# Attention inner loop regrouped from whole query pairs to 512-column half tiles: softmax exponent, high/low split, context matmuls, their slots, banks, counts and schedule

A Trainium2 kernel in raw Bass, reviewed for correctness before it was run.

## The reference

~~~python
import numpy as np
import jax
import jax.numpy as jnp
def _softmax(x, axis=-1):
    return jax.nn.softmax(x, axis=axis)
def _gelu(x):
    return jax.nn.gelu(x, approximate=True)
def _silu(x):
    return jax.nn.silu(x)
def _sigmoid(x):
    return jax.nn.sigmoid(x)
def _layernorm(x, axis=-1, eps=1e-05):
    m = jnp.mean(x, axis=axis, keepdims=True)
    v = jnp.var(x, axis=axis, keepdims=True)
    return (x - m) / jnp.sqrt(v + eps)
def _scatter_add(tgt, idx, src, axis=0):
    return tgt.at[idx].add(src)
def _segment_sum(src, seg, n):
    return jax.ops.segment_sum(src, seg, n)
kernel_name = 'mk_seq_preln_d1_jaxref_r4_43890f'
def setup_inputs(seed: int=0):
    np.random.seed(seed)
    _w = jnp.asarray
    def _L0_attn_setup():
        import jax, jax.numpy as jnp
        import numpy as np
        HEADS = 32
        key = jax.random.key(seed)
        ks = jax.random.split(key, 5)
        H = 1024
        B, S = (2, 512)
        w_scale = 1.0 / np.sqrt(H)
        return {'x': jax.random.normal(ks[0], (B, S, H), dtype=jnp.float32), 'attn_qkvw': jax.random.normal(ks[1], (H, 3 * H), dtype=jnp.float32) * w_scale, 'attn_qkvb': jax.random.normal(ks[2], (3 * H,), dtype=jnp.float32) * 0.02, 'attn_ow': jax.random.normal(ks[3], (H, H), dtype=jnp.float32) * w_scale, 'attn_ob': jax.random.normal(ks[4], (H,), dtype=jnp.float32) * 0.02}
    _L0_attn_in = _L0_attn_setup()
    def _L0_ffn_setup():
        import jax, jax.numpy as jnp
        import numpy as np
        D = 1024
        F = 2752
        B, S = (4, 512)
        key = jax.random.key(seed)
        k_x, k_g, k_u, k_d = jax.random.split(key, 4)
        scale = 0.02
        return {'x': jax.random.normal(k_x, (B, S, D), dtype=jnp.float32), 'W_gate': jax.random.normal(k_g, (F, D), dtype=jnp.float32) * scale, 'W_up': jax.random.normal(k_u, (F, D), dtype=jnp.float32) * scale, 'W_down': jax.random.normal(k_d, (D, F), dtype=jnp.float32) * scale}
    _L0_ffn_in = _L0_ffn_setup()
    _d = {'L0_attn_x': _L0_attn_in['x'], 'L0_attn_attn_qkvw': _L0_attn_in['attn_qkvw'], 'L0_attn_attn_qkvb': _L0_attn_in['attn_qkvb'], 'L0_attn_attn_ow': _L0_attn_in['attn_ow'], 'L0_attn_attn_ob': _L0_attn_in['attn_ob'], 'L0_ffn_W_gate': _L0_ffn_in['W_gate'], 'L0_ffn_W_up': _L0_ffn_in['W_up'], 'L0_ffn_W_down': _L0_ffn_in['W_down']}
    _x0 = _d['L0_attn_x']
    _d['L0_attn_x'] = jax.random.normal(jax.random.fold_in(jax.random.key(seed), 1), (2, 1024, 1024), dtype=_x0.dtype)
    del _x0
    return _d
def reference(L0_attn_x, L0_attn_attn_qkvw, L0_attn_attn_qkvb, L0_attn_attn_ow, L0_attn_attn_ob, L0_ffn_W_gate, L0_ffn_W_up, L0_ffn_W_down):
    def _L0_attn_ref(x, attn_qkvw, attn_qkvb, attn_ow, attn_ob):
        import jax, jax.numpy as jnp
        import numpy as np
        HEADS = 32
        B, S, H = x.shape
        hd = H // HEADS
        scale = 1.0 / np.sqrt(hd)
        qkv = x @ attn_qkvw + attn_qkvb
        qkv = qkv.reshape(B, S, 3, HEADS, hd)
        q = jnp.transpose(qkv[:, :, 0], (0, 2, 1, 3))
        k = jnp.transpose(qkv[:, :, 1], (0, 2, 1, 3))
        v = jnp.transpose(qkv[:, :, 2], (0, 2, 1, 3))
        scores = jnp.einsum('bhqd,bhkd->bhqk', q, k) * scale
        probs = jax.nn.softmax(scores, axis=-1)
        ctx = jnp.einsum('bhqk,bhkd->bhqd', probs, v)
        ctx = jnp.transpose(ctx, (0, 2, 1, 3)).reshape(B, S, H)
        return ctx @ attn_ow + attn_ob
    def _L0_ffn_ref(x, W_gate, W_up, W_down):
        import jax, jax.numpy as jnp
        import numpy as np
        D = 1024
        F = 2752
        B, S = (4, 512)
        out_shape = x.shape[:-1] + (W_down.shape[0],)
        xt = x.reshape(-1, x.shape[-1])
        up = xt @ W_up.T
        gate = jax.nn.silu(xt @ W_gate.T)
        y = gate * up @ W_down.T
        return y.reshape(out_shape)
    x = L0_attn_x
    x = x + _L0_attn_ref(_layernorm(x, axis=-1), L0_attn_attn_qkvw, L0_attn_attn_qkvb, L0_attn_attn_ow, L0_attn_attn_ob)
    x = x + _L0_ffn_ref(_layernorm(x, axis=-1), L0_ffn_W_gate, L0_ffn_W_up, L0_ffn_W_down)
    return x
_drawn_inputs = setup_inputs
def setup_inputs(seed=0):
    import zlib
    import numpy as np
    out = dict(_drawn_inputs(seed))
    spreads = {}
    factors = {'L0_attn_attn_qkvb': 2.756, 'L0_attn_attn_ob': 2.815}
    for name, (base, spread) in spreads.items():
        noise = np.random.default_rng([zlib.crc32(name.encode()), seed]).standard_normal(out[name].shape)
        drawn = base * np.exp(spread * noise) if base else spread * noise
        out[name] = jnp.asarray(drawn.astype(out[name].dtype))
    for name, factor in factors.items():
        out[name] = (out[name] * factor).astype(out[name].dtype)
    return out
~~~

## The kernel before

This version passed the check below.

Parts that the change does not touch are left out, as marked.

~~~python
import concourse.bass as bass
from concourse import mybir
from contextlib import ExitStack
B, S, H, HEADS, HD, F = 2, 1024, 1024, 32, 32, 2752
P = 128
KT = H // P
TT = S // P
NF = (F + P - 1) // P
FL = F - (NF - 1) * P
GH = 8
NG = HEADS // GH
ALL = B * HEADS
VW = 66
NPU = 3
LAG = 1
PAIRS = ALL * TT
MOVED = 20
LEAD = 48
PACE = 3
AHEAD = 11
EPS = 1e-5
SCALE = HD ** -0.5
POOL_PL = (1, 4, 6)
NU = NF - 1
CH = NF // 2
DP = TT // 2 * B
AHEAD_G = 5
RING = 7
NW = 3 * NG
FIRST = [(0,), (1,), (2, 3), (4, 5), (6, 7)]
PARTS = [[(0, 0)], [(1, 1), (0, 1), (0, 0)], [(1, 1), (0, 1)], [(0, 1), (0, 0)], [(1, 1), (0, 1), (0, 0), (1, 0)], [(1, 0)], [(1, 1)]]
TAKEN = [0, 2, 4, 6, 8, 10, 11, 11, 11]
TAKEN_4 = [0, 2, 4, 6, 7, 9, 11, 11, 11]
PLACE = [(0, 1, 2, 3, 4, 5, 6), (1, 2, 4)]
WHOLE = (0, 3, 5, 6)
def schedule():
# ... lines 37 to 42 left out
    follow = {}
    def due():
        clock[0] += 1
        for d in later:
            d[0] -= 1
        for d in [d for d in later if d[0] <= 0]:
            later.remove(d)
            step(*d[1])
            for units, s in follow.get(d[1][0], lambda *a: ())(*d[1][1:]):
                defer(units, *s)
    def until(*s):
        while s not in made:
            due()
# ... lines 56 to 325 left out
    rest, pend, sums, parts = [], [], [], []
    def context(j, t, half):
        if t == 0 and half == 0:
            while ("v", j // GH, TT - 1, KT - 1) not in made:
# ... lines 330 to 333 left out
            step("u", j, half)
            if half == 1:
                defer(2, "ust", j)
                if j % 4 == 3:
                    sums.append(j // 4)
    def inverse(c):
        until("ust", 4 * c + 3)
        step("zin", c)
        defer(6 if c < B * KT - 1 else 4, "zinv", c)
    last = 2 * PAIRS
    current = None
    for u in range(last):
        j, t, half = u // 16, u // 2 % TT, u % 2
        if u % 16 == 0:
            load_stack(j + 2)
        if u % 34 == 20 and u < 34 * TT:
            step("sload", u // 34)
            for h in range(2):
                defer(8 + 8 * h, "sstat", u // 34, h)
        if u == 34 * TT + 8:
# ... lines 354 to 360 left out
                defer(16 + 16 * n, "xbo", n)
        if sums and u % 4 == 2:
            c = sums.pop(0)
            inverse(c)
            parts += [(u + 9, c, 0), (u + 40, c, 1)]
        if parts and u >= parts[0][0]:
            _, c, h = parts.pop(0)
            until("rst", c)
            defer(1, "cin", c, h)
        if half == 0:
            if t == 0:
                until("mst", j)
            step("p", j, t)
            rest.append((j, t))
            if len(rest) > 1:
                pend.append(rest.pop(0))
                step("pl", *pend[-1])
            current = pend.pop(0) if len(pend) > LAG else None
        n = u + 2 * AHEAD
        if n < last:
            scores(n // 16, n // 2 % TT, n % 2)
        due()
        if current:
            context(*current, half)
        fill((u + 1) / 2)
    while rest:
        pend.append(rest.pop(0))
        step("pl", *pend[-1])
    while pend:
        j, t = pend.pop(0)
        for half in range(2):
            context(j, t, half)
            due()
    c = sums.pop(0)
    inverse(c)
    for h in range(2):
        defer(7 + h, "cin", c, h)
    run(bg)
    run(project(1))
    while later:
        due()
    feed_forward(step)
# ... lines 403 to 521 left out
def of_qk(c, what, half):
    return (c * 2 + what) * 2 + half + 1
def of_tile(j, t, half):
    return (j * TT + t) * 2 + half + 1
def of_split(i):
    return 4 * (i + 1)
def of_weights_of(i):
# ... lines 529 to 563 left out
def of_combined(m):
    q, f = divmod(m, CH)
    return sum(CH * (len(p) - 1) for p in PARTS[:q]) + (f + 1) * (len(PARTS[q]) - 1)
def of_y_part(block, j):
    return {"x": j, "z": DP + 2 * j, "u": DP + 2 * j + 1, "y": 3 * DP + j}[block] + 1
def of_pair_hi(n, i):
    return 4 * (i + 1) if n == 2 else 16 + 6 * (i + 1)
def of_pair(n, i):
    return 4 * (i + 1) if n == 2 else 16 + 8 * (i + 1)
def of_pair_tile(j, t):
    return j * TT + t + 1
def on_pool(n):
    return n % TT in POOL_PL and n // TT < ALL - 1
def pool_lows(n):
    heads = min(n // TT, ALL - 1)
    return heads * len(POOL_PL) + (sum(m < n % TT for m in POOL_PL) if heads < ALL - 1 else 0)
class Line:
    def __init__(self, engine, sems):
        self.engine, self.sems, self.passed = engine, sems, {}
    def wait_ge(self, name, n):
        if n > self.passed.get(name, 0):
            self.passed[name] = n
            self.engine.wait_ge(self.sems[name], n)
SEMS = ["d_const", "d_idt", "d_w", "g_wh", "a_wh", "v_wl", "p_tr", "a_xh", "v_xl", "v_st", "v_var", "a_sd", "v_rq", "v_n", "d_s", "v_ss",
        "p_v", "a_vh", "v_vl", "p_qk", "a_qh", "v_ql", "d_stg0", "d_stg1", "d_st0", "d_st1", "d_st2",
# ... lines 589 to 592 left out
        "p_g", "a_x", "v_po", "a_sl", "v_h", "g_hs", "v_ms", "g_t", "a_th", "v_tl", "a_sh", "v_sl", "a_dx", "v_dp", "g_y", "d_out", "p_y", "v_one", "g_one"] + [f"d_x{t}" for t in range(4)] + [f"d_t{i}" for i in range(CH)] + [f"d_a{q}" for q in range(7)]
SEMS += [f"d_wo{half}{n}" for half in range(2) for n in range(2)]
SEMS += ["d_wk0", "d_wk1", "d_ws0", "d_ws1", "d_bk"] + [f"d_b{q}" for q in range(7)] + [f"d_h{i}" for i in range(3)] + [f"d_yi{i}" for i in range(4)] + [f"d_n{t}" for t in range(TT)]
def program(nc, x, wqkv, bqkv, wo, bo, wgu, wt, wd, ident, out):
    f32, f32r = mybir.dt.float32, mybir.dt.float32r
    ALU, ACT, AX = mybir.AluOpType, mybir.ActivationFunctionType, mybir.AxisListType
    ctx = ExitStack()
    with ctx:
        s = {name: ctx.enter_context(nc.semaphore(name)) for name in SEMS}
        pp = ctx.enter_context(nc.psum_tensor("pp", [P, 2, 512], f32))
        ps = [pp[:, 0, :], pp[:, 1, :]] + [ctx.enter_context(nc.psum_tensor(f"ps{i}", [P, 512], f32)) for i in range(2, 8)]
        def sb(name, shape, dt=f32):
            return ctx.enter_context(nc.sbuf_tensor(name, shape, dt))
        base = -(-nc.sbuf_base // 32) * 32
        xh = sb("xh", [P, KT, S], f32r)
        xl = sb("xl", [P, KT, S], f32r)
        idt = sb("idt", [P, P])
        bqkv_c = sb("bqkv_c", [P, 3 * KT])
        mv = sb("mv", [P, 4, TT, 2])
        st6 = sb("st6", [P, TT, 12])
# ... lines 613 to 617 left out
        zone = nc.sbuf_base + (base - nc.sbuf_base) % 1024
        def at(name, kb, shape, dt=f32, start=None):
            return nc.alloc_sbuf_tensor_at(name, shape, dt, offset=(zone if start is None else start) + int(1024 * kb))
        wh = at("wh", 0, [P, 2, KT, 256], f32r)
        wl = at("wl", 16, [P, 2, KT, 256], f32r)
        wraw = at("wraw", 32, [P, KT, 256])
        stg = [at(f"stg{i}", 40 + 4 * i, [P, 2, 512], f32r) for i in range(2)]
        qst = [at(f"qst{i}", 48 + 8 * i, [P, S], f32r) for i in range(3)]
        kst = [at(f"kst{i}", 52 + 8 * i, [P, S], f32r) for i in range(3)]
        pu = [at(f"pu{i}", 72 + 8 * i, [P, 2, 512]) for i in range(NPU)]
        pl = [at(f"pl{i}", 72 + 8 * i, [P, 2, 512], f32r) for i in range(NPU)]
        phs = [at(f"ph{i}", (76, 84, 149, 32)[i], [P, 2, 512], f32r) for i in range(NPU + 1)]
        def ph_of(j, t):
            i = (of_pair_tile(j, t) - 1) % NPU
            return phs[i + (i == NPU - 1 and j >= MOVED)]
        uu = [at(f"uu{i}", 92 + 4 * i, [65, S]) for i in range(2)]
        mh = at("mh", 100, [TT, 2, P], f32r)
        ml = at("ml", 101, [TT, 2, P], f32r)
        vt = [at(f"vt{i}", (102, 118.5)[i], [P, TT, GH, VW], f32r) for i in range(2)]
        ca, cb, cr = ([at(f"{n}{i}", (135, 72)[i] + k, [P, 512]) for i in range(2)] for n, k in (("ca", 0), ("cb", 2), ("cr", 4)))
        ch, cl = ([at(f"{n}{i}", (135, 72)[i] + k, [P, 512], f32r) for i in range(2)] for n, k in (("ch", 2), ("cl", 4)))
        ln_x = [at(f"ln_x{i}", 80 + 4 * i, [P, H]) for i in range(4)]
        ln_n = [at(f"ln_n{i}", (40, 44, 120, 124)[i], [P, H]) for i in range(4)]
        ln_s = at("ln_s", 141, [P, H])
# ... lines 642 to 676 left out
        def internal(name, shape):
            return nc.dram_tensor(name, shape, f32, kind="Internal").ap()
# ... lines 679 to 689 left out
        plan = schedule()
        def halves(half):
            return slice(512 * half, 512 * half + 512)
        def tile_of(t):
            return slice(P * t, P * t + P)
        def tile_at(m):
# ... lines 696 to 730 left out
        def pe_program(e):
            pe = Line(e, s)
            freed = {}
            def claim(bank, name, n):
# ... lines 735 to 737 left out
                return ps[bank]
            def product3(dst, ah, al, bh, bl, k, last):
                e.matmul(dst, ah, bh, start=(k == 0), stop=False)
                e.matmul(dst, al, bh, start=False, stop=False)
                return e.matmul(dst, ah, bl, start=False, stop=last)
            for step in plan:
                what, *at_ = step
                if what == "tr":
# ... lines 746 to 751 left out
                        src = ln_n[t % 4]
                        if t >= 2:
                            pe.wait_ge("v_xl", of_tr(n, t - 2, g))
                    else:
                        bk_t, src = tr_bank(n, t, g), turn[n][t]
                        if t >= 2:
                            pe.wait_ge("a_e", of_pair_hi(n, t // 2 - 1))
                            pe.wait_ge("v_e", of_pair(n, t // 2 - 1))
                        elif n == 2:
                            pe.wait_ge("a_p", PAIRS)
                            pe.wait_ge("v_mx", of_tile(ALL - 1, TT - 1, 1))
                            pe.wait_ge("v_ml", ALL)
                            if 2 * t in freed:
                                pe.wait_ge(*freed[2 * t])
                                pe.wait_ge(*freed[2 * t + 1])
                        else:
                            pe.wait_ge("a_u", 2 * ALL)
                            pe.wait_ge("v_o", of_o(B * TT - 1, 1))
                    pe.wait_ge("d_idt", 16)
# ... lines 771 to 774 left out
                elif what == "v":
# ... lines 776 to 781 left out
                    if g == 0 and t == 0 and k % 2 == 0:
                        pe.wait_ge("v_wl", k // 2 + 1)
                    z, w = tile_of(t), 3 * g % 2
                    i = product3(bk[:, 0:256], xh[:, k, z], xl[:, k, z], wh[:, w, k, :], wl[:, w, k, :], k, k == KT - 1)
# ... lines 786 to 798 left out
                elif what == "a":
# ... lines 800 to 802 left out
                    bk_a = claim(bank_of[step], "v_mx", of_tile(j, t, half))
                    e.matmul(bk_a[:, :], qst[j % 3][:, tile_of(t)], kst[j % 3][:, halves(half)],
                             start=True, stop=True).then_inc(s["p_a"], 1)
                elif what == "mrow":
                    j, = at_
                    pe.wait_ge("v_mm", j + 1)
                    bk_a = claim(bank_of[step], "v_ml", j + 1)
                    e.transpose(bk_a[0:TT, 0:P], mm[:, j % 2, :], idt[:, :]).then_inc(s["p_m"], 1)
                elif what == "p":
                    j, t = at_
                    if t == 0:
                        pe.wait_ge(f"d_m{j % 2}", 32 * (j // 2 + 1))
                    pe.wait_ge("a_p", of_pair_tile(j, t) - 1)
                    e.matmul(pp[:, 0, :], kst[j % 3][:, tile_of(t)], qst[j % 3][:, halves(0)], start=True, stop=True)
                    e.matmul(pp[:, 1, :], kst[j % 3][:, tile_of(t)], qst[j % 3][:, halves(1)],
                             start=True, stop=True).then_inc(s["p_st"], 1)
                elif what == "ctx":
                    j, t, half = at_
                    n = of_pair_tile(j, t)
                    bk_c = ps[4 + half]
                    vv = vt[j // GH % 2][:, t, j % GH, 0:65]
                    if t == 0:
                        pe.wait_ge("a_u", 2 * (j - 1) + half + 1)
                        pe.wait_ge("v_vl", of_v(j // GH, TT - 1))
                        pe.wait_ge("v_one", 2)
                    pe.wait_ge("a_ph", n)
                    e.matmul(bk_c[0:65, :], vv, ph_of(j, t)[:, half, :], start=(t == 0), stop=False)
                    if on_pool(n - 1):
                        pe.wait_ge("g_pl", pool_lows(n))
                    else:
                        pe.wait_ge("v_pl", n - pool_lows(n))
                    e.matmul(bk_c[0:65, :], vv, pl[(n - 1) % NPU][:, half, :], start=False, stop=(t == TT - 1)).then_inc(s["p_pv"], 1)
                elif what == "o":
                    n, half, k = at_
                    sl, z = n % 3, halves(half)
                    if k == 0:
                        pe.wait_ge(f"d_ct{sl}", 32 * (n // 3 + 1))
                        bk = claim(bank_of["o", n, half], "v_o", of_o(n, half))
                    pe.wait_ge(f"d_wo{half}{k // 4}", 64)
                    i = product3(bk[:, :], ct[sl][:, 0, k, :], ct[sl][:, 1, k, :], xh[:, k, z], xl[:, k, z], k, k == KT - 1)
                    if k == KT - 1:
# ... lines 844 to 890 left out
        def act_program(e):
            act = Line(e, s)
            for what, *at_ in plan:
# ... lines 894 to 902 left out
                elif what == "whi" and at_[0] < 2:
                    i, n = at_
                    act.wait_ge("d_w", 16 * (i + 1))
                    e.activation(wh[:, i, 2 * n:2 * n + 2], wraw[:, 2 * n:2 * n + 2, :], ACT.Copy).then_inc(s["a_wh"], 1)
                elif what == "trh":
                    n, t, g = at_
# ... lines 909 to 914 left out
                    act.wait_ge("p_tr", of_tr(n, t, g))
                    e.activation(xh[:, 4 * g:4 * g + 4, tile_of(t)], bk[:, :].rearrange("p (k c) -> p k c", k=4), ACT.Copy).then_inc(s["a_xh"], 1)
                elif what == "vh":
                    g, t = at_
                    act.wait_ge("p_v", of_v(g, t))
                    if g >= 2:
                        act.wait_ge("p_pv", of_tile(GH * (g - 1) - 1, TT - 1, 1))
                    else:
                        act.wait_ge("p_tr", of_tr(0, TT - 1, 1) if g else 0)
                    src = ps[bank_of["v", g, t]][:, 0:256].rearrange("p (h d) -> p h d", d=HD)
                    e.activation(vt[g % 2][:, t, :, 0:HD], src, ACT.Copy).then_inc(s["a_vh"], 1)
                elif what == "qh":
                    c, kind, half = at_
                    n = of_qk(c, kind, half)
                    sl = (n - 1) % 2
                    act.wait_ge("p_qk", n)
                    act.wait_ge("d_const", 16)
                    act.wait_ge("p_tr", of_tr(c // KT, TT - 1, 1))
                    act.wait_ge(f"d_stg{sl}", 32 * ((n - 1) // 2))
                    bias = bqkv_c[:, KT * kind + c % KT:KT * kind + c % KT + 1]
                    e.activation(stg[sl][:, 0, :], ps[bank_of["qk", c, kind, half]][:, :], ACT.Identity, bias=bias).then_inc(s["a_qh"], 1)
                elif what == "ones":
                    act.wait_ge("v_n", of_norm(0, TT - 1))
                elif what == "p":
                    j, t = at_
                    n = of_pair_tile(j, t)
                    sl = (n - 1) % NPU
                    act.wait_ge("p_st", n)
                    act.wait_ge("p_pv", 2 * (n - NPU))
                    e.activation(pu[sl][:, :, :], pp[:, :, :], ACT.Exp, scale=SCALE).then_inc(s["a_p"], 1)
                    if j >= MOVED:
                        act.wait_ge("v_wl", of_split(NW - 1))
                    act.wait_ge("a_p", n)
                    e.activation(ph_of(j, t)[:, :, :], pu[sl][:, :, :], ACT.Copy).then_inc(s["a_ph"], 1)
                elif what == "u":
                    j, half = at_
                    act.wait_ge("p_pv", of_tile(j, TT - 1, half))
                    act.wait_ge(f"d_u{j % 2}", 48 * (j // 2))
                    e.activation(uu[j % 2][:, halves(half)], ps[4 + half][0:65, :], ACT.Copy).then_inc(s["a_u"], 1)
                elif what == "ch":
                    c, half = at_
                    n = of_part(c, half)
                    i = int(n == 2 * B * KT)
# ... lines 958 to 963 left out
                elif what == "ohi":
                    i, = at_
                    act.wait_ge("d_o", 16 * (i + 1))
                    act.wait_ge("d_os", 32 * i)
                    e.activation(ohi[:, :, :], oraw[:, :, :], ACT.Copy).then_inc(s["a_oh"], 1)
                elif what == "e":
                    n, i = at_
# ... lines 971 to 975 left out
                    for q, m, g in moves:
                        act.wait_ge("p_tr", of_tr(n, 2 * i + m, g))
                        src = tr_bank(n, m, g)[:, :].rearrange("p (k c) -> p k c", k=4)
                        to = eh[WHOLE.index(q)][:, :, :] if n == 3 and q in (5, 6) else part[q]
                        e.activation(to, src, ACT.Copy).then_inc(s["a_e"], 1)
                    if n == 3:
                        for k, q in enumerate((0, 3)):
                            act.wait_ge("v_e", of_pair(n, i) - 7)
                            e.activation(eh[k][:, :, :], part[q], ACT.Copy).then_inc(s["a_e"], 1)
                elif what == "bhi":
                    b, m = at_
# ... lines 987 to 993 left out
                    for i in range(2):
                        z = slice(2 * i, 2 * i + 2)
                        e.activation(bh[q][:, z, :], block_raw(b, m)[:, z, :], ACT.Copy).then_inc(s["a_bh"], 1)
                elif what == "gsp":
                    u, q = at_
# ... lines 999 to 1003 left out
                    if n < RING:
                        act.wait_ge("p_o", of_o(B * TT - (3, 1)[n > 4], 1))
                    e.activation(gh[n % RING][:, :, :], gu_operand(u, q), ACT.Copy).then_inc(s["a_gh"], 1)
                elif what == "g":
                    u, q = at_
# ... lines 1009 to 1042 left out
        def dve_program(e):
# ... lines 1044 to 1060 left out
            for what, *at_ in plan:
# ... lines 1062 to 1102 left out
                elif what == "nnorm":
# ... lines 1104 to 1107 left out
                    e.tensor_scalar(src[:, :], src[:, :], mv[:, n, r, 0:1], rq[:, n, r:r + 1],
                                    ALU.subtract, ALU.mult).then_inc(s["v_n"], 1)
                elif what == "trl":
                    n, t, g = at_
                    bk = ps[bank_of["tr", n, t, g]] if n == 1 else ps[2 * (t % 2) + g]
                    dve.wait_ge("a_xh", of_tr(n, t, g))
                    z, k = tile_of(t), slice(4 * g, 4 * g + 4)
                    e.tensor_tensor(xl[:, k, z], bk[:, :].rearrange("p (k c) -> p k c", k=4), xh[:, k, z], ALU.subtract).then_inc(s["v_xl"], 1)
                elif what == "wlo":
                    i, n = at_
                    sl, z = i % 2, slice(2 * n, 2 * n + 2)
                    dve.wait_ge(*of_wh(i, n))
                    e.tensor_tensor(wl[:, sl, z], wraw[:, z, :], wh[:, sl, z], ALU.subtract).then_inc(s["v_wl"], 1)
                elif what == "vl":
                    g, t = at_
                    dve.wait_ge("a_vh", of_v(g, t))
                    src = ps[bank_of["v", g, t]][:, 0:256].rearrange("p (h d) -> p h d", d=HD)
                    hi, lo = vt[g % 2][:, t, :, 0:HD], vt[g % 2][:, t, :, HD:2 * HD]
                    e.tensor_tensor(lo, src, hi, ALU.subtract).then_inc(s["v_vl"], 1)
                elif what == "ql":
                    c, kind, half = at_
# ... lines 1129 to 1132 left out
                    e.scalar_tensor_tensor(stg[sl][:, 1, :], ps[bank_of["qk", c, kind, half]][:, :], bias, stg[sl][:, 0, :],
                                           ALU.add, ALU.subtract).then_inc(s["v_ql"], 1)
                elif what == "ones":
                    dve.wait_ge("p_tr", of_tr(0, TT - 1, 1))
                    for i in range(2):
                        e.memset(vt[i][:, :, :, 64:65].bitcast(f32), 1.0).then_inc(s["v_one"], 1)
                elif what == "a":
                    j, t, half = at_
                    dve.wait_ge("p_a", of_tile(j, t, half))
                    e.reduce_max(mx[:, j % 2, t, half:half + 1], ps[bank_of["a", j, t, half]][:, :], AX.X).then_inc(s["v_mx"], 1)
                elif what == "mm":
                    j, = at_
                    dve.wait_ge("v_mx", of_tile(j, TT - 1, 1))
                    e.reduce_max(mm[:, j % 2, :], mx[:, j % 2, :, :], AX.X).then_inc(s["v_mm"], 1)
                elif what == "mrow":
                    j, = at_
                    bk = ps[bank_of["mrow", j]]
                    dve.wait_ge("p_m", j + 1)
                    dve.wait_ge(f"d_m{j % 2}", 32 * (j // 2))
                    e.tensor_copy(mh[:, j % 2, :], bk[0:TT, 0:P]).then_inc(s["v_mh"], 1)
                    dve.wait_ge("v_mh", j + 1)
                    e.tensor_tensor(ml[:, j % 2, :], bk[0:TT, 0:P], mh[:, j % 2, :], ALU.subtract).then_inc(s["v_ml"], 1)
                elif what == "pl":
                    j, t = at_
                    n = of_pair_tile(j, t)
                    sl = (n - 1) % NPU
                    if not on_pool(n - 1):
                        dve.wait_ge("a_ph", n)
                        e.tensor_tensor(pl[sl][:, :, :], pu[sl][:, :, :], ph_of(j, t)[:, :, :], ALU.subtract).then_inc(s["v_pl"], 1)
                elif what == "zinv":
                    c, = at_
                    dve.wait_ge(f"d_z{c % 2}", 16 * (c // 2 + 1))
                    e.reciprocal(zt[c % 2][:, :], zt[c % 2][:, :]).then_inc(s["v_r"], 1)
                elif what == "cdiv":
                    c, half = at_
                    if c == B * KT - 1:
                        dve.wait_ge(f"d_c{half}", 96 if half else 96 * of_part(c, half))
                        e.tensor_tensor(ca[half][:, :], ca[half][:, :], cb[half][:, :], ALU.add).then_inc(s["v_cs"], 1)
                        dve.wait_ge("v_cs", 2 * half + 1)
                        e.tensor_tensor(ca[half][:, :], ca[half][:, :], cr[half][:, :], ALU.mult).then_inc(s["v_cs"], 1)
                elif what == "cl":
# ... lines 1174 to 1177 left out
                    bias = bqkv_c[:, 2 * KT + c % KT:2 * KT + c % KT + 1]
                    e.scalar_tensor_tensor(cl[i][:, :], ca[i][:, :], bias, ch[i][:, :], ALU.add, ALU.subtract).then_inc(s["v_cl"], 1)
                elif what == "olo":
                    i, = at_
                    dve.wait_ge("a_oh", i + 1)
                    e.tensor_tensor(olo[:, :, :], oraw[:, :, :], ohi[:, :, :], ALU.subtract).then_inc(s["v_ol"], 1)
                elif what == "osum":
                    n, half = at_
                    z = halves(half)
                    dve.wait_ge("p_o", of_o(n, half))
                    dve.wait_ge("g_xr", n + 1)
                    e.tensor_tensor(xr[n % 3][:, z], ps[bank_of["o", n, half]][:, :], xr[n % 3][:, z], ALU.add).then_inc(s["v_o"], 1)
                elif what == "e":
                    n, i = at_
# ... lines 1192 to 1196 left out
                    dve.wait_ge("a_e", copied + 3)
                    e.tensor_tensor(part[3], b12, part[0], ALU.subtract).then_inc(s["v_e"], 1)
                    dve.wait_ge("a_e", copied + 4)
                    e.tensor_tensor(part[2], b22, part[2], ALU.subtract).then_inc(s["v_e"], 1)
                    dve.wait_ge("v_e", first + 1)
                    e.tensor_tensor(part[1], b22, part[3], ALU.subtract).then_inc(s["v_e"], 1)
                    dve.wait_ge("v_e", first + 3)
                    e.scalar_tensor_tensor(part[4], b21, -1.0, part[1], ALU.mult, ALU.add).then_inc(s["v_e"], 1)
                    if n == 3:
                        e.tensor_tensor(el[2][:, :, :], b21, eh[2][:, :, :], ALU.subtract).then_inc(s["v_e"], 1)
                        e.tensor_tensor(el[3][:, :, :], b22, eh[3][:, :, :], ALU.subtract).then_inc(s["v_e"], 1)
                        for k, q in enumerate((0, 3)):
                            dve.wait_ge("a_e", copied + 5 + k)
                            e.tensor_tensor(el[k][:, :, :], part[q], eh[k][:, :, :], ALU.subtract).then_inc(s["v_e"], 1)
                elif what == "blo":
                    b, m = at_
                    q = PLACE[b][m]
                    for i in range(2):
                        z = slice(2 * i, 2 * i + 2)
                        dve.wait_ge("a_bh", of_block(b, m) - 1 + i)
                        e.tensor_tensor(bl[q][:, z, :], block_raw(b, m)[:, z, :], bh[q][:, z, :], ALU.subtract).then_inc(s["v_bl"], 1)
                elif what == "gsp":
                    u, q = at_
# ... lines 1220 to 1272 left out
                elif what == "hsp":
                    v, = at_
                    dve.wait_ge("a_sh", v + 1)
                    e.tensor_tensor(sl_[v % 3][:, :, :], sraw[v % 3][:, :, :], sh[v % 3][:, :, :], ALU.subtract).then_inc(s["v_sl"], 1)
                elif what == "tsp":
                    m, = at_
                    a = m % (2 * CH)
                    dve.wait_ge("a_th", m + 1)
                    e.tensor_tensor(tl[a][:, :], traw[a][:, :], th[a][:, :], ALU.subtract).then_inc(s["v_tl"], 1)
                elif what == "y":
                    v, = at_
# ... lines 1284 to 1307 left out
        def pool_program(e):
# ... lines 1309 to 1314 left out
            for what, *at_ in plan:
                if what == "whi" and at_[0] >= 2:
                    i, n = at_
                    sl, z = i % 2, slice(2 * n, 2 * n + 2)
                    pool.wait_ge("d_w", 16 * (i + 1))
                    pool.wait_ge(*of_kept(i - 2))
                    g, kind = divmod(i - 2, 3)
                    if kind == 0:
                        pool.wait_ge("p_v", of_v(g, TT - 1))
                    else:
                        pool.wait_ge("p_qk", of_qk(2 * g + 1, kind - 1, 1))
                    e.tensor_scalar(wh[:, sl, z], wraw[:, z, :], 1.0, 0.0, ALU.mult, ALU.add).then_inc(s["g_wh"], 1)
                elif what == "pl":
                    j, t = at_
                    n = of_pair_tile(j, t)
                    sl = (n - 1) % NPU
                    if on_pool(n - 1):
                        pool.wait_ge("a_ph", n)
                        e.tensor_tensor(pl[sl][:, :, :], pu[sl][:, :, :], ph_of(j, t)[:, :, :], ALU.subtract).then_inc(s["g_pl"], 1)
                elif what == "cdiv":
                    c, half = at_
                    n = of_part(c, half)
                    if n < 2 * B * KT - 1:
                        pool.wait_ge("d_c0", 96 * n)
                        e.tensor_tensor(ca[0][:, :], ca[0][:, :], cb[0][:, :], ALU.add).then_inc(s["g_cs"], 1)
                        pool.wait_ge("g_cs", 2 * n - 1)
                        e.tensor_tensor(ca[0][:, :], ca[0][:, :], cr[0][:, :], ALU.mult).then_inc(s["g_cs"], 1)
                elif what == "xbo":
# ... lines 1343 to 1346 left out
                elif what == "gs":
                    u, = at_
                    if u % NF < NU:
# ... lines 1350 to 1359 left out
                        pool.wait_ge("g_s", of_weights(u, 0))
                        e.tensor_tensor(a21, a11, a21, ALU.subtract).then_inc(s["g_s"], 1)
                        e.tensor_tensor(s1, s0, a11, ALU.subtract).then_inc(s["g_s"], 1)
                elif what == "gs4":
                    u, = at_
                    s1 = gs[u % 2][1][:, :, :]
                    pool.wait_ge("g_s", of_weights(u, 2))
                    pool.wait_ge("v_gl", of_operand(u, 1))
                    e.tensor_tensor(s1, graw[u % 2][:, 0, 4:8, :], s1, ALU.subtract).then_inc(s["g_s"], 1)
                elif what == "hs":
                    g, = at_
# ... lines 1371 to 1379 left out
                    e.tensor_tensor(s1, z0, z1, ALU.add).then_inc(s["g_hs"], 1)
                    e.tensor_tensor(s3, y0, z0, ALU.subtract).then_inc(s["g_hs"], 1)
                    pool.wait_ge("g_hs", 4 * g + 1)
                    e.tensor_tensor(s2, s1, y0, ALU.subtract).then_inc(s["g_hs"], 1)
                    pool.wait_ge("g_hs", 4 * g + 3)
                    e.tensor_tensor(s4, y1, s2, ALU.subtract).then_inc(s["g_hs"], 1)
                elif what == "tadd":
                    m, = at_
# ... lines 1388 to 1402 left out
        def sp_program(e):
# ... lines 1404 to 1407 left out
            for what, *at_ in plan:
# ... lines 1409 to 1420 left out
                elif what == "nload":
                    n, t = at_
                    if n == 1:
                        if t in (3, 4):
                            sp.wait_ge(f"d_stg{t - 3}", 32 * (of_qk(KT - 1, 1, 1) // 2))
                        elif t > 4:
                            sp.wait_ge("p_tr", of_tr(1, t - 5, 1))
                        elif t == 2:
                            sp.wait_ge("v_ss", TT)
                        elif t == 1:
                            sp.wait_ge("p_pv", of_tile(MOVED - 1, TT - 1, 1))
                        src = x[1, tile_of(t), :]
                    else:
                        if t >= 2:
                            sp.wait_ge("p_tr", of_tr(n, t - 2, 1))
                        elif n == 3:
                            sp.wait_ge("p_tr", of_tr(2, TT - 2 + t, 1))
                        else:
                            sp.wait_ge("d_cs", 32 * of_part(B * KT - 1, 1))
                            sp.wait_ge("p_st", PAIRS)
                            sp.wait_ge("p_a", of_tile(ALL - 1, TT - 1, 1))
                            sp.wait_ge("p_pv", of_tile(ALL - 1, TT - 1, 1))
                            for i in range(2):
                                sp.wait_ge(f"d_u{i}", 48 * ALL // 2)
                                sp.wait_ge(f"d_m{i}", 32 * ALL // 2)
                        r = tile_at(t) + TT * (n - 2)
                        if n == 2:
                            sp.wait_ge(f"d_ys{r % 3}", 16 * (r // 3 + 1))
                        else:
                            for i in range(3):
                                sp.wait_ge(f"d_ys{i}", 16 * len(range(i, B * TT, 3)))
                        src = y_d[n - 2, tile_of(tile_at(t)), :]
                    copy(turn[n][t][:, :], src, f"d_n{t}")
                elif what == "wload":
                    i, = at_
                    sp.wait_ge("v_wl", of_split(i - 1) if i else 0)
                    g, kind = divmod(i % NW, 3)
                    copy(wraw[:, :, :], wqkv[(2, 0, 1)[kind], g], "d_w")
                elif what == "wst":
                    i, n = at_
                    z = slice(2 * n, 2 * n + 2)
                    sp.wait_ge("v_wl", i * 4 + n + 1)
                    for part, src in enumerate((wh, wl)):
                        copy(w_d[part, i, :, z, :], src[:, i % 2, z], f"d_wk{i % 2}")
                elif what == "wpair":
                    i, n = at_
                    z = slice(2 * n, 2 * n + 2)
                    sp.wait_ge(*of_kept(i - NW))
                    sp.wait_ge(*of_kept(NW - 2 + i % 2))
                    g, kind = divmod(i - 2, 3)
                    if kind == 0:
# ... lines 1472 to 1479 left out
                    sl = (n - 1) % 2
                    sp.wait_ge("v_ql", n)
                    for part in range(2):
                        copy((q_d, k_d)[kind][part, tile_of(c), halves(half)], stg[sl][:, part, :], f"d_stg{sl}")
                elif what == "stack":
                    j, = at_
                    m = of_qk(j // 4, 1, 1)
                    sp.wait_ge("d_stg0", 32 * (m // 2))
                    sp.wait_ge("d_stg1", 32 * (m // 2))
                    sp.wait_ge("p_st", of_pair_tile(j - 3, TT - 1) if j >= 3 else 0)
                    rows = slice(HD * j, HD * j + HD)
                    for r, (qp, kp) in enumerate(((0, 0), (0, 1), (1, 0))):
                        copy(qst[j % 3][HD * r:HD * r + HD, :], q_d[qp, rows, :], f"d_st{j % 3}")
                        copy(kst[j % 3][HD * r:HD * r + HD, :], k_d[kp, rows, :], f"d_st{j % 3}")
                    if j >= 3:
                        sp.wait_ge("g_one", 9)
                        copy(qst[j % 3][96:98, :], qst[j % 3][98:100, :], f"d_st{j % 3}")
                elif what == "mst":
                    j, = at_
# ... lines 1499 to 1517 left out
                elif what == "cin":
# ... lines 1519 to 1522 left out
                    if i:
                        sp.wait_ge("p_pv", of_tile(ALL - 1, TT - 1, 1))
                    else:
                        sp.wait_ge("d_cs", 32 * (n - 1))
# ... lines 1527 to 1697 left out
def kernel(L0_attn_x, L0_attn_attn_qkvw, L0_attn_attn_qkvb, L0_attn_attn_ow, L0_attn_attn_ob,
# ... lines 1699 to 1719 left out
    args = [nc.dram_tensor(f"in_{n}", a.shape, mybir.dt.from_np(a.dtype), kind="ExternalInput").ap() for n, a in arrays.items()]
    args.append(nc.dram_tensor("out_0", (B, S, H), mybir.dt.float32, kind="ExternalOutput").ap())
# ... lines 1722 to 1725 left out
~~~

## The change

The change processes each key tile of a head in two separate 512-query halves. Scores alternate between PSUM banks 0 and 1, and five small `pu`/`ph`/`pl` slots replace the three wide ones and the spare `ph` regions. ScalarE evaluates Exp twice from PSUM, once in fp32 and once rounded to float32r, so the high part no longer needs a copy that waits on the first result. Semaphore counts, Pool's share of the low parts and the context lag are restated per half tile.

~~~diff
--- before.py
+++ after.py
@@ -10,18 +10,16 @@
 GH = 8
 NG = HEADS // GH
 ALL = B * HEADS
 VW = 66
-NPU = 3
-LAG = 1
-PAIRS = ALL * TT
-MOVED = 20
+NPU = 5
+LAG = 3
 LEAD = 48
 PACE = 3
 AHEAD = 11
 EPS = 1e-5
 SCALE = HD ** -0.5
-POOL_PL = (1, 4, 6)
+POOL_PL = (1, 4, 7, 10, 13)
 NU = NF - 1
 CH = NF // 2
 DP = TT // 2 * B
 AHEAD_G = 5
@@ -339,10 +337,9 @@
     def inverse(c):
         until("ust", 4 * c + 3)
         step("zin", c)
         defer(6 if c < B * KT - 1 else 4, "zinv", c)
-    last = 2 * PAIRS
-    current = None
+    last = 2 * ALL * TT
     for u in range(last):
         j, t, half = u // 16, u // 2 % TT, u % 2
         if u % 16 == 0:
             load_stack(j + 2)
@@ -366,32 +363,28 @@
         if parts and u >= parts[0][0]:
             _, c, h = parts.pop(0)
             until("rst", c)
             defer(1, "cin", c, h)
-        if half == 0:
-            if t == 0:
-                until("mst", j)
-            step("p", j, t)
-            rest.append((j, t))
-            if len(rest) > 1:
-                pend.append(rest.pop(0))
-                step("pl", *pend[-1])
-            current = pend.pop(0) if len(pend) > LAG else None
+        if t == 0:
+            until("mst", j)
+        step("p", j, t, half)
+        rest.append((j, t, half))
+        if len(rest) > 1:
+            pend.append(rest.pop(0))
+            step("pl", *pend[-1])
         n = u + 2 * AHEAD
         if n < last:
             scores(n // 16, n // 2 % TT, n % 2)
         due()
-        if current:
-            context(*current, half)
+        if len(pend) > LAG:
+            context(*pend.pop(0))
         fill((u + 1) / 2)
     while rest:
         pend.append(rest.pop(0))
         step("pl", *pend[-1])
     while pend:
-        j, t = pend.pop(0)
-        for half in range(2):
-            context(j, t, half)
-            due()
+        context(*pend.pop(0))
+        due()
     c = sums.pop(0)
     inverse(c)
     for h in range(2):
         defer(7 + h, "cin", c, h)
@@ -569,15 +562,13 @@
 def of_pair_hi(n, i):
     return 4 * (i + 1) if n == 2 else 16 + 6 * (i + 1)
 def of_pair(n, i):
     return 4 * (i + 1) if n == 2 else 16 + 8 * (i + 1)
-def of_pair_tile(j, t):
-    return j * TT + t + 1
 def on_pool(n):
-    return n % TT in POOL_PL and n // TT < ALL - 1
+    return n % 16 in POOL_PL and n // 16 < ALL - 1
 def pool_lows(n):
-    heads = min(n // TT, ALL - 1)
-    return heads * len(POOL_PL) + (sum(m < n % TT for m in POOL_PL) if heads < ALL - 1 else 0)
+    heads = min(n // 16, ALL - 1)
+    return heads * len(POOL_PL) + (sum(m < n % 16 for m in POOL_PL) if heads < ALL - 1 else 0)
 class Line:
     def __init__(self, engine, sems):
         self.engine, self.sems, self.passed = engine, sems, {}
     def wait_ge(self, name, n):
@@ -598,10 +589,9 @@
     ALU, ACT, AX = mybir.AluOpType, mybir.ActivationFunctionType, mybir.AxisListType
     ctx = ExitStack()
     with ctx:
         s = {name: ctx.enter_context(nc.semaphore(name)) for name in SEMS}
-        pp = ctx.enter_context(nc.psum_tensor("pp", [P, 2, 512], f32))
-        ps = [pp[:, 0, :], pp[:, 1, :]] + [ctx.enter_context(nc.psum_tensor(f"ps{i}", [P, 512], f32)) for i in range(2, 8)]
+        ps = [ctx.enter_context(nc.psum_tensor(f"ps{i}", [P, 512], f32)) for i in range(8)]
         def sb(name, shape, dt=f32):
             return ctx.enter_context(nc.sbuf_tensor(name, shape, dt))
         base = -(-nc.sbuf_base // 32) * 32
         xh = sb("xh", [P, KT, S], f32r)
@@ -623,14 +613,11 @@
         wraw = at("wraw", 32, [P, KT, 256])
         stg = [at(f"stg{i}", 40 + 4 * i, [P, 2, 512], f32r) for i in range(2)]
         qst = [at(f"qst{i}", 48 + 8 * i, [P, S], f32r) for i in range(3)]
         kst = [at(f"kst{i}", 52 + 8 * i, [P, S], f32r) for i in range(3)]
-        pu = [at(f"pu{i}", 72 + 8 * i, [P, 2, 512]) for i in range(NPU)]
-        pl = [at(f"pl{i}", 72 + 8 * i, [P, 2, 512], f32r) for i in range(NPU)]
-        phs = [at(f"ph{i}", (76, 84, 149, 32)[i], [P, 2, 512], f32r) for i in range(NPU + 1)]
-        def ph_of(j, t):
-            i = (of_pair_tile(j, t) - 1) % NPU
-            return phs[i + (i == NPU - 1 and j >= MOVED)]
+        pu = [at(f"pu{i}", 72 + 4 * i, [P, 512]) for i in range(NPU)]
+        pl = [at(f"pl{i}", 72 + 4 * i, [P, 512], f32r) for i in range(NPU)]
+        ph = [at(f"ph{i}", 74 + 4 * i, [P, 512], f32r) for i in range(NPU)]
         uu = [at(f"uu{i}", 92 + 4 * i, [65, S]) for i in range(2)]
         mh = at("mh", 100, [TT, 2, P], f32r)
         ml = at("ml", 101, [TT, 2, P], f32r)
         vt = [at(f"vt{i}", (102, 118.5)[i], [P, TT, GH, VW], f32r) for i in range(2)]
@@ -757,9 +744,9 @@
                         if t >= 2:
                             pe.wait_ge("a_e", of_pair_hi(n, t // 2 - 1))
                             pe.wait_ge("v_e", of_pair(n, t // 2 - 1))
                         elif n == 2:
-                            pe.wait_ge("a_p", PAIRS)
+                            pe.wait_ge("a_ph", of_tile(ALL - 1, TT - 1, 1))
                             pe.wait_ge("v_mx", of_tile(ALL - 1, TT - 1, 1))
                             pe.wait_ge("v_ml", ALL)
                             if 2 * t in freed:
                                 pe.wait_ge(*freed[2 * t])
@@ -808,31 +795,31 @@
                     pe.wait_ge("v_mm", j + 1)
                     bk_a = claim(bank_of[step], "v_ml", j + 1)
                     e.transpose(bk_a[0:TT, 0:P], mm[:, j % 2, :], idt[:, :]).then_inc(s["p_m"], 1)
                 elif what == "p":
-                    j, t = at_
+                    j, t, half = at_
+                    n = of_tile(j, t, half)
                     if t == 0:
                         pe.wait_ge(f"d_m{j % 2}", 32 * (j // 2 + 1))
-                    pe.wait_ge("a_p", of_pair_tile(j, t) - 1)
-                    e.matmul(pp[:, 0, :], kst[j % 3][:, tile_of(t)], qst[j % 3][:, halves(0)], start=True, stop=True)
-                    e.matmul(pp[:, 1, :], kst[j % 3][:, tile_of(t)], qst[j % 3][:, halves(1)],
+                        pe.wait_ge("v_one", 2)
+                    pe.wait_ge("a_ph", n - 2)
+                    e.matmul(ps[(n - 1) % 2][:, :], kst[j % 3][:, tile_of(t)], qst[j % 3][:, halves(half)],
                              start=True, stop=True).then_inc(s["p_st"], 1)
                 elif what == "ctx":
                     j, t, half = at_
-                    n = of_pair_tile(j, t)
-                    bk_c = ps[4 + half]
+                    n = of_tile(j, t, half)
+                    bk, sl = ps[4 + half], (n - 1) % NPU
                     vv = vt[j // GH % 2][:, t, j % GH, 0:65]
                     if t == 0:
                         pe.wait_ge("a_u", 2 * (j - 1) + half + 1)
                         pe.wait_ge("v_vl", of_v(j // GH, TT - 1))
-                        pe.wait_ge("v_one", 2)
                     pe.wait_ge("a_ph", n)
-                    e.matmul(bk_c[0:65, :], vv, ph_of(j, t)[:, half, :], start=(t == 0), stop=False)
+                    e.matmul(bk[0:65, :], vv, ph[sl][:, :], start=(t == 0), stop=False)
                     if on_pool(n - 1):
                         pe.wait_ge("g_pl", pool_lows(n))
                     else:
                         pe.wait_ge("v_pl", n - pool_lows(n))
-                    e.matmul(bk_c[0:65, :], vv, pl[(n - 1) % NPU][:, half, :], start=False, stop=(t == TT - 1)).then_inc(s["p_pv"], 1)
+                    e.matmul(bk[0:65, :], vv, pl[sl][:, :], start=False, stop=(t == TT - 1)).then_inc(s["p_pv"], 1)
                 elif what == "o":
                     n, half, k = at_
                     sl, z = n % 3, halves(half)
                     if k == 0:
@@ -935,18 +922,15 @@
                     e.activation(stg[sl][:, 0, :], ps[bank_of["qk", c, kind, half]][:, :], ACT.Identity, bias=bias).then_inc(s["a_qh"], 1)
                 elif what == "ones":
                     act.wait_ge("v_n", of_norm(0, TT - 1))
                 elif what == "p":
-                    j, t = at_
-                    n = of_pair_tile(j, t)
-                    sl = (n - 1) % NPU
+                    j, t, half = at_
+                    n = of_tile(j, t, half)
+                    bk, sl = ps[(n - 1) % 2], (n - 1) % NPU
                     act.wait_ge("p_st", n)
-                    act.wait_ge("p_pv", 2 * (n - NPU))
-                    e.activation(pu[sl][:, :, :], pp[:, :, :], ACT.Exp, scale=SCALE).then_inc(s["a_p"], 1)
-                    if j >= MOVED:
-                        act.wait_ge("v_wl", of_split(NW - 1))
-                    act.wait_ge("a_p", n)
-                    e.activation(ph_of(j, t)[:, :, :], pu[sl][:, :, :], ACT.Copy).then_inc(s["a_ph"], 1)
+                    act.wait_ge("p_pv", n - NPU)
+                    e.activation(pu[sl][:, :], bk[:, :], ACT.Exp, scale=SCALE).then_inc(s["a_p"], 1)
+                    e.activation(ph[sl][:, :], bk[:, :], ACT.Exp, scale=SCALE).then_inc(s["a_ph"], 1)
                 elif what == "u":
                     j, half = at_
                     act.wait_ge("p_pv", of_tile(j, TT - 1, half))
                     act.wait_ge(f"d_u{j % 2}", 48 * (j // 2))
@@ -1152,14 +1136,14 @@
                     e.tensor_copy(mh[:, j % 2, :], bk[0:TT, 0:P]).then_inc(s["v_mh"], 1)
                     dve.wait_ge("v_mh", j + 1)
                     e.tensor_tensor(ml[:, j % 2, :], bk[0:TT, 0:P], mh[:, j % 2, :], ALU.subtract).then_inc(s["v_ml"], 1)
                 elif what == "pl":
-                    j, t = at_
-                    n = of_pair_tile(j, t)
+                    j, t, half = at_
+                    n = of_tile(j, t, half)
                     sl = (n - 1) % NPU
                     if not on_pool(n - 1):
                         dve.wait_ge("a_ph", n)
-                        e.tensor_tensor(pl[sl][:, :, :], pu[sl][:, :, :], ph_of(j, t)[:, :, :], ALU.subtract).then_inc(s["v_pl"], 1)
+                        e.tensor_tensor(pl[sl][:, :], pu[sl][:, :], ph[sl][:, :], ALU.subtract).then_inc(s["v_pl"], 1)
                 elif what == "zinv":
                     c, = at_
                     dve.wait_ge(f"d_z{c % 2}", 16 * (c // 2 + 1))
                     e.reciprocal(zt[c % 2][:, :], zt[c % 2][:, :]).then_inc(s["v_r"], 1)
@@ -1324,14 +1308,14 @@
                     else:
                         pool.wait_ge("p_qk", of_qk(2 * g + 1, kind - 1, 1))
                     e.tensor_scalar(wh[:, sl, z], wraw[:, z, :], 1.0, 0.0, ALU.mult, ALU.add).then_inc(s["g_wh"], 1)
                 elif what == "pl":
-                    j, t = at_
-                    n = of_pair_tile(j, t)
+                    j, t, half = at_
+                    n = of_tile(j, t, half)
                     sl = (n - 1) % NPU
                     if on_pool(n - 1):
                         pool.wait_ge("a_ph", n)
-                        e.tensor_tensor(pl[sl][:, :, :], pu[sl][:, :, :], ph_of(j, t)[:, :, :], ALU.subtract).then_inc(s["g_pl"], 1)
+                        e.tensor_tensor(pl[sl][:, :], pu[sl][:, :], ph[sl][:, :], ALU.subtract).then_inc(s["g_pl"], 1)
                 elif what == "cdiv":
                     c, half = at_
                     n = of_part(c, half)
                     if n < 2 * B * KT - 1:
@@ -1426,19 +1410,17 @@
                         elif t > 4:
                             sp.wait_ge("p_tr", of_tr(1, t - 5, 1))
                         elif t == 2:
                             sp.wait_ge("v_ss", TT)
-                        elif t == 1:
-                            sp.wait_ge("p_pv", of_tile(MOVED - 1, TT - 1, 1))
                         src = x[1, tile_of(t), :]
                     else:
                         if t >= 2:
                             sp.wait_ge("p_tr", of_tr(n, t - 2, 1))
                         elif n == 3:
                             sp.wait_ge("p_tr", of_tr(2, TT - 2 + t, 1))
                         else:
                             sp.wait_ge("d_cs", 32 * of_part(B * KT - 1, 1))
-                            sp.wait_ge("p_st", PAIRS)
+                            sp.wait_ge("p_st", of_tile(ALL - 1, TT - 1, 1))
                             sp.wait_ge("p_a", of_tile(ALL - 1, TT - 1, 1))
                             sp.wait_ge("p_pv", of_tile(ALL - 1, TT - 1, 1))
                             for i in range(2):
                                 sp.wait_ge(f"d_u{i}", 48 * ALL // 2)
@@ -1485,9 +1467,9 @@
                     j, = at_
                     m = of_qk(j // 4, 1, 1)
                     sp.wait_ge("d_stg0", 32 * (m // 2))
                     sp.wait_ge("d_stg1", 32 * (m // 2))
-                    sp.wait_ge("p_st", of_pair_tile(j - 3, TT - 1) if j >= 3 else 0)
+                    sp.wait_ge("p_st", of_tile(j - 3, TT - 1, 1) if j >= 3 else 0)
                     rows = slice(HD * j, HD * j + HD)
                     for r, (qp, kp) in enumerate(((0, 0), (0, 1), (1, 0))):
                         copy(qst[j % 3][HD * r:HD * r + HD, :], q_d[qp, rows, :], f"d_st{j % 3}")
                         copy(kst[j % 3][HD * r:HD * r + HD, :], k_d[kp, rows, :], f"d_st{j % 3}")
~~~

## The check

The check is the build for the chip, then a run in the instruction-level simulator with its race detector on. The run must end, and the outputs must be finite and agree with the reference within bounds. The ways it can end:

A. it passes
B. a data race: two accesses to the same memory (SBUF, PSUM or DRAM) that nothing orders, a PSUM bank conflict among them
C. a semaphore race: a wait that different increments can meet, or an increment or clear that is not ordered with a wait and can change what the wait sees
D. deadlock or hang: instructions wait on each other for ever, whether the build finds the cycle, the simulator stops, or the run times out
E. NaN or inf turns up in an output or on the way
F. wrong values: finite, but they differ from the reference by more than the check allows
G. a read of memory that was never written or still holds another tile's data, or an access out of bounds
H. the build refuses the kernel: no space, an operand or instruction that the hardware rules do not allow, or a check of the builder such as low-precision accumulation
I. the chip stops the program with an error

## The review, before the run

**SBUF slots.** `pu[i]` and `pl[i]` sit at 72+4i and `ph[i]` at 74+4i, each 2 KiB. Five slots fill 72 to 92 and stop where `uu` begins. The old layout covered the same range plus 149 and 32, which are now free, so dropping the `MOVED` waits is consistent.

**Slot reuse.** Trip u issues p(u), pl(u-1) and ctx(u-4). ScalarE waits `p_pv >= n - NPU`, which for n = u+1 is tile index u-5. That context was issued one trip earlier, so there is neither overwrite nor cycle.

**Pool/Vector counts.** `pool_lows(n)` gives five per 16 tiles and includes index n-1. `n - pool_lows(n)` is the matching Vector count. Pool's share stops at head `ALL - 1`. Safe.

**Banks 0 and 1.** PE waits `a_ph >= n - 2` before rewriting `ps[(n - 1) % 2]`. The second Exp is the last reader. The later transposes wait for the final `a_ph`. Safe.

**Stacks.** `p_st` now counts half tiles, and `stack` and `nload` use `of_tile`. Safe.

**Double Exp.** Consumers wait only on `a_ph`, while `pu` is signalled by `a_p`. The old wait on `a_p` between the two activations is gone. This relies on ScalarE completing in order, which is plausible for a strict FIFO. Numerically `pu - ph` is still the rounding remainder.

**Least trusted: the Python name `bk` in `pe_program`.** The context step used `bk_c = ps[4 + half]`. It now says `bk, sl = ps[4 + half], (n - 1) % NPU`.

The projection steps are cut per k. The `o` step assigns `bk = claim(bank_of["o", n, half], ...)` only under `if k == 0`. Its later k steps use whatever `bk` holds: `product3(bk[:, :], ...)`. The `v` step likewise writes `product3(bk[:, 0:256], ...)`, and its step tuple also carries k. Its assignment is in omitted lines, but a claim once per k group is the natural form. The other interleaved steps avoid this name with `bk_a` and `bk_t`.

These k steps do appear to interleave with contexts. `fill((u + 1) / 2)` runs after `context(...)` on every trip. That is about 2 background units per trip. Batch 0 has about 512 k steps (256 for v, 256 for q/k). A group of eight k steps therefore spans several contexts.

After a context runs, the rest of an open group is sent to bank 4 or 5 with `start=False`. It adds into the context accumulator, and the proper projection bank keeps only a partial sum. The values would be wrong.

Ordering breaks as well. At trip 18, ctx(0, 7, 0) finishes bank 4 and ScalarE's `u` step reads `ps[4][0:65, :]` after `p_pv`. The following fill can send a k > 0 matmul into that same `ps[4]`. Nothing makes that matmul wait for `a_u`; only the next head's t == 0 context has that wait. This is a PE write against a ScalarE read in one bank, repeated at later heads while background work lasts. The Trainium skill's PSUM page says such same-bank accesses must be separated by a semaphore and are not arbitrated.

The stray `p_v` increment still arrives from the misdirected last k step, so no hang follows. Without a race detector the result would be finite wrong values. With it on, the bank 4/5 race should be reported before outputs are compared.

**Remaining doubt.** The omitted `v` and `qk` lines might set `bk` on every k, and `o` might never overlap a context. In that case the change would pass. Stray rows 65–127 of banks 4/5 could also be flagged as unwritten or NaN.

Chances: A 0.19, B 0.53, C 0.01, D 0.02, E 0.04, F 0.13, G 0.04, H 0.03, I 0.01.

Forecast: B

## The result

The version read memory that it had not written, or went out of bounds.

~~~text
RuntimeError: Attempt to read data for psum tensor ps4 (id: 5) accessed memory that's partially uninitialized
~~~

## The repair

A later version passed the same check. Against the failing version:

~~~diff
--- before.py
+++ after.py
@@ -801,30 +801,30 @@
                     if t == 0:
                         pe.wait_ge(f"d_m{j % 2}", 32 * (j // 2 + 1))
                         pe.wait_ge("v_one", 2)
                     pe.wait_ge("a_ph", n - 2)
                     e.matmul(ps[(n - 1) % 2][:, :], kst[j % 3][:, tile_of(t)], qst[j % 3][:, halves(half)],
                              start=True, stop=True).then_inc(s["p_st"], 1)
                 elif what == "ctx":
                     j, t, half = at_
                     n = of_tile(j, t, half)
-                    bk, sl = ps[4 + half], (n - 1) % NPU
+                    bk_c, sl = ps[4 + half], (n - 1) % NPU
                     vv = vt[j // GH % 2][:, t, j % GH, 0:65]
                     if t == 0:
                         pe.wait_ge("a_u", 2 * (j - 1) + half + 1)
                         pe.wait_ge("v_vl", of_v(j // GH, TT - 1))
                     pe.wait_ge("a_ph", n)
-                    e.matmul(bk[0:65, :], vv, ph[sl][:, :], start=(t == 0), stop=False)
+                    e.matmul(bk_c[0:65, :], vv, ph[sl][:, :], start=(t == 0), stop=False)
                     if on_pool(n - 1):
                         pe.wait_ge("g_pl", pool_lows(n))
                     else:
                         pe.wait_ge("v_pl", n - pool_lows(n))
-                    e.matmul(bk[0:65, :], vv, pl[sl][:, :], start=False, stop=(t == TT - 1)).then_inc(s["p_pv"], 1)
+                    e.matmul(bk_c[0:65, :], vv, pl[sl][:, :], start=False, stop=(t == TT - 1)).then_inc(s["p_pv"], 1)
                 elif what == "o":
                     n, half, k = at_
                     sl, z = n % 3, halves(half)
                     if k == 0:
                         pe.wait_ge(f"d_ct{sl}", 32 * (n // 3 + 1))
                         bk = claim(bank_of["o", n, half], "v_o", of_o(n, half))
                     pe.wait_ge(f"d_wo{half}{k // 4}", 64)
                     i = product3(bk[:, :], ct[sl][:, 0, k, :], ct[sl][:, 1, k, :], xh[:, k, z], xl[:, k, z], k, k == KT - 1)
                     if k == KT - 1:
~~~

## Why

The fault is a Python name in `pe_program`. The context step now says `bk, sl = ps[4 + half], (n - 1) % NPU`, where the passing version said `bk_c = ps[4 + half]`. `pe_program` is one function with one loop over the plan, so `bk` keeps its value from one step to the next.

The projections depend on that. A group of products is cut into one step per k. The `o` step shows the form: `bk = claim(bank_of["o", n, half], ...)` runs only under `if k == 0`, and every k then writes through `bk[:, :]`. The `v` step also writes `product3(bk[:, 0:256], ...)`; its assignment is in lines left out.

The schedule puts contexts inside such groups. In a trip, `context(*pend.pop(0))` comes before `fill((u + 1) / 2)`, which emits background steps. Tile 0 enters `pend` on trip 1, and `len(pend) > LAG` with `LAG = 3` first holds on trip 4. So the first context is tile (0, 0, 0), and it leaves `bk` equal to `ps[4]`. Every later half-0 context does the same, and every half-1 context leaves `ps[5]`.

If a group is open at that point, its next k step goes to `ps4` instead of its own bank. In `product3`, all three matmuls have `start=False` when k > 0, so they accumulate rather than begin a new sum. The destination `bk[:, 0:256]` or `bk[:, :]` names all 128 partitions.

The context matmuls write only `bk[0:65, :]`, that is rows 0 to 64 over 512 columns. An accumulation over 128 rows therefore meets some rows with data and some without, which fits "partially uninitialized".

The other step shown inside the attention loop that reads bank 4 by a fixed number is `u`; the banks behind `bank_of` are in lines left out. It reads `ps[4 + half][0:65, :]`, and the contexts have filled every one of those elements, so it does not fit the message.

The Trainium skill's PSUM page adds a detail. A matmul sets the written bits over whole 32-partition quadrants, so a 65-row output also marks rows 65 to 95 while leaving their data alone. An accumulation there adds to data nobody wrote. Whether the simulator objected to those rows, to rows 96 to 127 or to both is not shown.

The repair changes three lines: the assignment to `bk_c, sl` and the two context matmuls that now use `bk_c[0:65, :]`. All three belong together. After them, no context step touches `bk`, so a group that spans a context goes on in the bank it claimed.

This is a cure, not a silencing. The stray writes disappear, and nothing is pre-filled to satisfy the checker.

The rest of the rewrite stands unchanged in the passing version: the five slots, the double Exp without the `a_p` wait, the `a_ph` waits on banks 0 and 1, the new counts and the moved `v_one` wait. None of it caused this failure.

The evidence does not settle which projection step made the failing access or on which trip. It also does not show whether the race detector would have objected to banks 4 and 5 later, because the run stopped first (not run).

## On a chip

Yes, though no chip run is shown. By the Trainium skill's PSUM page, a matmul without `first_mm` adds wherever the written bit is set, and the chip does not guard against a misuse of this, so both the context rows and the misdirected projection would be wrong. The code shown also leaves no wait between a stray matmul that follows a head's last context in `ps[4]` and ScalarE's `u` read of that bank, so a bank collision is possible if the two overlap in time.

## The review in hindsight

The review named the cause, the reused name `bk`, and described the stray `start=False` matmul into banks 4 and 5. It chose the wrong letter.

The step that went wrong is "With it on, the bank 4/5 race should be reported before outputs are compared." This compares the race only with the final comparison of values. It assumes that nothing earlier would stop the run. The right hazard appears one paragraph later, "Stray rows 65–127 of banks 4/5 could also be flagged as unwritten or NaN", but as a leftover doubt, and G got 0.04.

The order could have been estimated from the code. The first context falls on trip 4. The race described needs ScalarE's `u` read after ctx(0, 7, 0), which the review itself placed at trip 18. Between them lie the fills of trips 4 to 17. At the review's own 2 units a trip that is about 28 units, more than two groups of eight if each unit is one k step, with a context on every trip. A stray k > 0 matmul would thus come well before that read. Its output `bk[:, 0:256]` or `bk[:, :]` set against `bk[0:65, :]` shows at once that it accumulates on rows no context has written.

## What to carry to other kernels

When one long function emits many interleaved steps, treat each local name that is set on only some trips as state, and check that no other branch assigns it while a group is open. Once such a fault is found, follow the first stray access itself before its later consequences: compare its rows and columns with what has been written there. An accumulating matmul with a taller output than the bank's earlier writer may meet unwritten rows, and the checker can stop there before any race or wrong value shows.
